# A change to a kernel

A Trainium2 kernel in raw Bass. Each change is traced through the code before it is run; then its result is given, and at the end why.

## The inputs

From the reference program:

~~~python
kernel_name = 'mk_adaln_d1_jaxref_r8_ff96c9'
~~~

The reference program's inputs, by name, type and shape:

~~~text
L0_attn_x: float32 [16, 256, 128]
L0_attn_w_q: float32 [128, 128]
L0_attn_w_k: float32 [128, 128]
L0_attn_w_v: float32 [128, 128]
L0_attn_w_o: float32 [128, 128]
L0_ffn_k0: bool [256, 512]
L0_ffn_k1: bool [512, 512]
L0_ffn_k2: bool [512, 128]
L0_ffn_s0: float32 []
L0_ffn_s1: float32 []
L0_ffn_s2: float32 []
L0_c: float32 [16, 128]
L0_wmod: float32 [128, 768]
~~~

## The kernel

This version passes the check below. Parts that the changes do not touch are left out, as marked.

~~~python
import concourse.bass as bass
from concourse import mybir
from contextlib import ExitStack
import numpy as np
BATCHES, SEQ, EMB, HEADS = 16, 256, 128, 16
HEAD_DIM = EMB // HEADS
HIDDEN = 512
LANES = 128
TILES = SEQ // LANES
PARTS = 3
PRODUCTS = [(0, 0), (0, 1), (0, 2), (1, 0), (1, 1), (2, 0)]
STACK = len(PRODUCTS) * HEAD_DIM
SCORE_ROWS = STACK + PARTS
MCOLS = PARTS * HEADS
RING = 4
QUAD = 4
EPS = 1e-5
TWO_BF16_ONES = float(np.array([0x3F803F80], np.uint32).view(np.float32)[0])
GROUP = 4
# ... lines 20 to 27 stand in the diff
    def __init__(self, turn, k):
        self.turn, self.k = turn, k
        self.slot, self.pair = k % RING, k % 2
        self.known = k if isinstance(turn, int) else None
    def plus(self, d):
        return Batch(self.turn, self.k + d)
    def exists(self):
        return self.known is None or 0 <= self.known < BATCHES
    def number(self):
        return self.turn * RING + self.k
    def count(self, each, extra):
        return self.turn * (RING * each) + (self.k * each + extra)
    def in_slot(self, each):
        return self.turn * each + (self.k // RING + 1) * each
    def capped(self, ahead):
        n = self.count(1, ahead)
        return min(n, BATCHES) if isinstance(n, int) else n
def wait(engine, sem, value):
    if not isinstance(value, int) or value > 0:
        engine.wait_ge(sem, value)
def adaln_block(nc: bass.Bass, x, wq, wk, wv, wo, rope, eye, c_t, wmod, k0, k1, k2, scales, out):
    f32, f32r, bf16, u8 = mybir.dt.float32, mybir.dt.float32r, mybir.dt.bfloat16, mybir.dt.uint8
    ALU, ACT, AX = mybir.AluOpType, mybir.ActivationFunctionType, mybir.AxisListType
    x_v = x.rearrange("b (p t) e -> p b t e", t=TILES)
    out_v = out.rearrange("b (p t) e -> p b t e", t=TILES)
    ctx = ExitStack()
    with ctx:
        def sb(name, shape, dt=f32):
            return ctx.enter_context(nc.sbuf_tensor(name, shape, dt))
        def ps(name, shape):
            return ctx.enter_context(nc.psum_tensor(name, shape, f32))
        def sem(name):
            return ctx.enter_context(nc.semaphore(name))
        X = sb("X", [LANES, BATCHES, TILES, EMB])
        WQ = sb("WQ", [EMB, 2, EMB])
        WK = sb("WK", [EMB, 2, EMB])
        WV = sb("WV", [EMB, EMB])
        WO = sb("WO", [EMB, EMB])
        ROPE = sb("ROPE", [LANES, 2, 2 * SEQ])
        EYE = sb("EYE", [LANES, LANES])
        EYEB = sb("EYEB", [LANES, LANES], bf16)
        CT = sb("CT", [EMB, BATCHES])
        SILU = sb("SILU", [EMB, 3, BATCHES])
        WMOD = sb("WMOD", [EMB, 6 * EMB])
        MOD = sb("MOD", [EMB, 6, BATCHES])
        GATE = sb("GATE", [EMB, 4, 2, BATCHES])
# ... lines 74 to 77 left out
        BN = sb("BN", [LANES, TILES, 6])
        MEANVAR = sb("MEANVAR", [LANES, 2, TILES, 2])
        CONST = sb("CONST", [LANES, 3, GROUP])
        LN = sb("LN", [LANES, 4, TILES])
        XH = sb("XH", [LANES, TILES, EMB])
        HT = sb("HT", [EMB, SEQ])
# ... lines 84 to 86 left out
        QKP = [sb(f"QKP{n}", [LANES, 2, PARTS, SEQ], bf16) for n in range(2)]
        ST = [sb(f"ST{r}", [LANES, HEADS // 2, 2, SEQ], bf16) for r in range(RING)]
        VS = [sb(f"VS{r}", [LANES, TILES, HEADS, 32]) for r in range(RING)]
        NMAX = sb("NMAX", [LANES, 2, TILES, 2, HEADS // 2])
        NREST = sb("NREST", [LANES, TILES, 2, HEADS // 2])
        NPART = sb("NPART", [LANES, TILES, LANES], bf16)
        MROW = sb("MROW", [MCOLS, SEQ], bf16)
        PT = sb("PT", [LANES, 2 * QUAD, TILES, SEQ])
        OTS = sb("OTS", [LANES, HEADS // QUAD, SEQ])
# ... lines 96 to 102 stand in the diff
        W0 = sb("W0", [EMB, HIDDEN], f32r)
        W1 = sb("W1", [LANES, BLOCKS, HIDDEN], f32r)
        W2 = sb("W2", [LANES, BLOCKS, EMB], f32r)
        FBN = sb("FBN", [LANES, GROUP, 6])
        FMV = sb("FMV", [LANES, GROUP, 2])
        FLN = sb("FLN", [LANES, 4, GROUP])
        FXH = sb("FXH", [LANES, GROUP, EMB])
        FH = sb("FH", [EMB, 2, SEQ])
        WDIFF = sb("WDIFF", [EMB, HIDDEN])
        FHHI = sb("FHHI", [EMB, 2 * SEQ], f32r)
        FHLO = sb("FHLO", [EMB, 2 * SEQ], f32r)
        HI = [sb(f"HI{n}", [LANES, BLOCKS, GROUP * LANES], f32r) for n in range(2)]
        LO = [sb(f"LO{n}", [LANES, BLOCKS, GROUP * LANES], f32r) for n in range(2)]
        FY = sb("FY", [EMB, 2, SEQ])
        OUT = sb("OUT", [LANES, GROUP, EMB])
        S1 = [ps(f"S1{n}", [LANES, TILES, SEQ]) for n in range(3)]
        S2 = [ps(f"S2{n}", [LANES, TILES, SEQ]) for n in range(2)]
# ... lines 120 to 125 stand in the diff
        x_loaded = [sem(f"x_loaded{n}") for n in range(5)]
        eye_loaded, wqk_loaded, wv_loaded, wo_loaded = sem("eye_loaded"), sem("wqk_loaded"), sem("wv_loaded"), sem("wo_loaded")
        gates_loaded, rope_loaded = sem("gates_loaded"), sem("rope_loaded")
        mod_loaded = sem("mod_loaded")
        ffn_loaded = sem("ffn_loaded")
        npart_set = sem("npart_set")
        ones_set, row_ones_set, eyeb_set = sem("ones_set"), sem("row_ones_set"), sem("eyeb_set")
        c_exp, silu_step, mod_ready, mod_step = sem("c_exp"), sem("silu_step"), sem("mod_ready"), sem("mod_step")
        bn_ready, stats_ready, ln_step, ln_ready = sem("bn_ready"), sem("stats_ready"), sem("ln_step"), sem("ln_ready")
        xhat_ready, xT_ready, hT_ready = sem("xhat_ready"), sem("xT_ready"), sem("hT_ready")
        q_ready, k_ready, v_ready, v_copied = sem("q_ready"), sem("k_ready"), sem("v_ready"), sem("v_copied")
        turned_q, turned_k, sum_ready = sem("turned_q"), sem("turned_k"), sem("sum_ready")
        part1, rest_ready, part2, part3 = sem("part1"), sem("rest_ready"), sem("part2"), sem("part3")
        stack_ready = [sem(f"stack_ready{n}") for n in range(RING)]
        mrows_ready = [sem(f"mrows_ready{n}") for n in range(RING)]
        s1_ready, max_ready, mpart_step, mparts_ready = sem("s1_ready"), sem("max_ready"), sem("mpart_step"), sem("mparts_ready")
# ... lines 142 to 149 stand in the diff
        sign_step, wdiff_ready = sem("sign_step"), sem("wdiff_ready")
        block_ready, hi_ready, lo_ready = sem("block_ready"), sem("hi_ready"), sem("lo_ready")
        y_ready, y_gated, y_back, out_ready, out_stored = (sem("y_ready"), sem("y_gated"), sem("y_back"),
                                                           sem("out_ready"), sem("out_stored"))
        STACK_DMAS = 2 * len(PRODUCTS)
        X_CHUNKS = [0, 1, 2, 4, 8, 16]
        def s1_bank(h):
            return 1 if h == HEADS - 1 else h % 3
# ... lines 158 to 163 stand in the diff
            return PA
        def x_chunk(b):
            return max(n for n in range(5) if X_CHUNKS[n] <= b)
        def layer_bank(g, layer, f):
            if layer == 0:
                f = (1, 2, 0, 1)[f] if isinstance(g, int) and g == 0 else (4, 0, 1, 2)[f]
            return FBANKS[f][:, :, :].rearrange("p a t -> p (a t)")
        block = ctx.enter_context(nc.Block())
        @block.sync
        def _(sp):
# ... lines 174 to 177 left out
            sp.dma_start(WMOD[:, 0:2 * EMB], wmod[:, 0:2 * EMB]).then_inc(mod_loaded, 16)
            sp.dma_start(EYE[:, :], eye).then_inc(eye_loaded, 16)
# ... lines 180 to 184 left out
            sp.dma_start(WMOD[:, 2 * EMB:6 * EMB], wmod[:, 2 * EMB:6 * EMB]).then_inc(gates_loaded, 16)
            sp.dma_start(SCALE[:, :], scales.to_broadcast([LANES, 3])).then_inc(gates_loaded, 16)
            load_x(2)
            sp.dma_start(WO[:, :], wo).then_inc(wo_loaded, 16)
# ... lines 189 to 193 left out
            def stack(b, parts, last):
                wait(sp, parts, b.count(1, 1))
                if b.known is not None and b.known < RING and last == 0:
                    sp.wait_ge(row_ones_set, b.known + 1)
                for j, (qp, kp) in enumerate(PRODUCTS):
                    for half in range(2 if max(qp, kp) == last else 0):
# ... lines 200 to 202 left out
            def max_rows(b):
                wait(sp, mT_copied, b.count(1, 1))
# ... lines 205 to 208 left out
            def whole_stack(b):
                for last, parts in enumerate((part1, part2, part3)):
                    stack(b, parts, last)
            def iteration(b):
                if b.plus(1).exists():
                    max_rows(b.plus(1))
                if b.plus(3).exists():
                    whole_stack(b.plus(3))
# ... lines 217 to 222 left out
            iteration(Batch(0, 0))
            with sp.Fori(0, 3) as turn:
                for j in range(RING):
                    iteration(Batch(turn, 1 + j))
            for b in range(13, BATCHES):
                iteration(Batch(0, b))
            for g in range(GROUPS):
                sp.wait_ge(out_ready, g + 1)
                sp.dma_start(out_v[:, 2 * g:2 * g + 2, :, :], OUT[:, :, :]).then_inc(out_stored, 16)
# ... lines 232 to 237 stand in the diff
                pool.memset(VS[r][:, :, :, HEAD_DIM + 1:32], 0.0)
                pool.memset(VS[r][:, :, :, HEAD_DIM:HEAD_DIM + 1], 1.0).then_inc(ones_set, 1)
            def layer_norm(b):
                wait(pool, stats_ready, b.count(1, 1))
                wait(pool, xhat_ready, b.count(1, 0))
                mv = MEANVAR[:, b.pair]
                pool.tensor_tensor(LN[:, 0, :], mv[:, :, 1], CONST[:, 1, 0:TILES], ALU.add).then_inc(ln_step, 1)
                pool.tensor_tensor(LN[:, 2, :], mv[:, :, 0], CONST[:, 2, 0:TILES], ALU.mult).then_inc(ln_step, 1)
                wait(pool, ln_step, b.count(3, 1))
                pool.tensor_tensor(LN[:, 1, :], LN[:, 0, :], CONST[:, 0, 0:TILES], ALU.pow).then_inc(ln_step, 1)
                wait(pool, ln_step, b.count(3, 3))
                pool.tensor_tensor(LN[:, 3, :], LN[:, 2, :], LN[:, 1, :], ALU.mult).then_inc(ln_ready, 1)
# ... lines 250 to 262 left out
                                   ALU.subtract).then_inc(part3, 1)
            def first_part(b):
                if b.k > 1 or b.known is None:
                    before = b.plus(-2)
                    wait(pool, stack_ready[before.slot], before.in_slot(16 * STACK_DMAS))
                wait(pool, s2_ready, b.count(HEADS, -(RING - 1) * HEADS))
                pool.tensor_tensor(QKP[b.pair][:, :, 0, :], TURNED[:, :, 0:SEQ], TURNED[:, :, SEQ:2 * SEQ],
                                   ALU.add).then_inc(part1, 1)
# ... lines 271 to 279 stand in the diff
            row_ones(0)
            pool.wait_ge(row_ones_set, 1)
            layer_norm(Batch(0, 0))
            row_ones(1)
            layer_norm(Batch(0, 1))
            constants(0)
            pool.memset(NPART[:, :, :], 0.0).then_inc(npart_set, 1)
            constants(1)
            for n in range(2):
                pool.wait_ge(turned_k, n + 1)
                first_part(Batch(0, n))
                pool.wait_ge(sum_ready, n + 1)
                pool.wait_ge(part1, n + 1)
                second_part(Batch(0, n))
                if n == 0:
                    layer_norm(Batch(0, 2))
# ... lines 296 to 301 stand in the diff
            with pool.Fori(0, 3) as turn:
                for j in range(RING):
                    iteration(Batch(turn, 1 + j))
            pool.wait_ge(ffn_loaded, 48)
            pool.wait_ge(sign_step, 5)
            pool.tensor_scalar(W1[:, :, :], U1[:, :, :], SIGN2[:, 0, 1:2], SIGN2[:, 1, 1:2],
                               ALU.mult, ALU.add).then_inc(fw_ready, 1)
            pool.tensor_scalar(W2[:, :, :], U2[:, :, :], 2.0, -1.0, ALU.mult, ALU.add).then_inc(fw_ready, 1)
            def f_norm(g):
                pool.wait_ge(f_stats, g + 1)
                if not isinstance(g, int) or g > 0:
                    pool.wait_ge(f_xhat, g)
                pool.tensor_tensor(FLN[:, 0, :], FMV[:, :, 1], CONST[:, 1, :], ALU.add).then_inc(f_ln_step, 1)
                pool.wait_ge(f_ln_step, g * 3 + 1)
                pool.tensor_tensor(FLN[:, 1, :], FLN[:, 0, :], CONST[:, 0, :], ALU.pow).then_inc(f_ln_step, 1)
                pool.wait_ge(f_ln_step, g * 3 + 2)
                pool.tensor_tensor(FLN[:, 2, :], FMV[:, :, 0], FLN[:, 1, :], ALU.mult).then_inc(f_ln_step, 1)
                pool.wait_ge(f_ln_step, g * 3 + 3)
                pool.tensor_tensor(FLN[:, 3, :], FLN[:, 2, :], CONST[:, 2, :], ALU.mult).then_inc(f_ln, 1)
            def h_low(g):
# ... lines 322 to 330 stand in the diff
        @block.scalar
        def _(act):
            act.wait_ge(mod_loaded, 32)
            act.activation(SILU[:, 0, :], CT[:, :], ACT.Exp, scale=-1.0).then_inc(c_exp, 1)
            def normalise(b):
                wait(act, ln_ready, b.count(1, 1))
                wait(act, xT_ready, b.count(1, 0))
                for t in range(TILES):
                    ins = act.activation(XH[:, t, :], X[:, at(b), t, :], ACT.Identity,
                                         bias=LN[:, 3, t:t + 1], scale=LN[:, 1, t:t + 1])
                ins.then_inc(xhat_ready, 1)
            def at(b):
                return b.known if b.known is not None else bass.ds(b.number(), 1)
            def col(tile, j, b):
                n = b.number() if b.known is None else b.known
                return tile[:, j, bass.ds(n, 1)] if b.known is None else tile[:, j, n:n + 1]
            def modulate(b):
                wait(act, xT_ready, b.count(1, 1))
                if b.known == 0:
                    act.wait_ge(mod_step, 2)
                act.activation(HT[:, :], PA[:, 0:SEQ], ACT.Identity, bias=col(MOD, 0, b),
                               scale=col(MOD, 1, b)).then_inc(hT_ready, 1)
            def copy_v(b):
                wait(act, v_ready, b.count(1, 1))
                wait(act, pv_ready, b.count(4, -4 * (RING - 1)))
                if b.known is not None and b.known < RING:
                    act.wait_ge(ones_set, b.known + 1)
                act.activation(VS[b.slot][:, :, :, 0:HEAD_DIM],
                               projection_bank(b, "v")[:, 0:SEQ].rearrange("p (t h d) -> p t h d", t=TILES, h=HEADS),
                               ACT.Copy).then_inc(v_copied, 1)
            def exps(b, h):
                wait(act, s2_ready, b.count(HEADS, h + 1))
                if h % QUAD == 0:
                    wait(act, pv_ready, b.count(4, h // QUAD - 1))
                act.activation(PT[:, h % (2 * QUAD), :, :], S2[h % 2][:, :, :], ACT.Exp).then_inc(exp_ready, 1)
            def copy_ot(b, half):
                wait(act, pv_ready, b.count(4, 2 * half + 2))
                wait(act, y_turned, b.count(2, 0))
                act.activation(OTS[:, 2 * half:2 * half + 2, :], OT[:, :, :],
                               ACT.Copy).then_inc(ot_copied, 1)
            def copy_yt(b):
                wait(act, yT_ready, b.count(1, 1))
                wait(act, o_ready, b.count(1, 0))
                act.activation(YT[:, :], PB[:, 0:SEQ], ACT.Copy).then_inc(yT_copied, 1)
            def copy_mt(b):
                wait(act, mT_ready, b.count(1, 1))
                if b.k > 0 or b.known is None:
# ... lines 378 to 389 stand in the diff
                    if b.exists():
                        exps(b, h)
                    if tail.exists():
                        if h == ACT_AT["copy_ot1"]:
# ... lines 394 to 401 stand in the diff
                        if h == ACT_AT["modulate"]:
                            modulate(prep)
                        if h == ACT_AT["copy_v"]:
                            copy_v(prep)
                    if b.exists() and h == ACT_AT["copy_ot0"]:
                        copy_ot(b, 0)
                    if b.known == BATCHES - 1 and h == FIRST_AT["turn"]:
                        f_mod(0)
                    if b.plus(1).exists() and h == ACT_AT["copy_mt"]:
                        copy_mt(b.plus(1))
            normalise(Batch(0, 0))
            for n in range(3):
                modulate(Batch(0, n))
                if n < 2:
# ... lines 416 to 421 stand in the diff
                    iteration(Batch(turn, 1 + j))
            for b in range(13, BATCHES - 1):
                iteration(Batch(0, b))
            def f_mod(g):
                act.wait_ge(f_xT, g + 1)
                if not isinstance(g, int) or g > 0:
                    act.wait_ge(f_hlo, g)
                for u in range(2):
                    n = g * 2 + u
                    c = slice(n, n + 1) if isinstance(g, int) else bass.ds(n, 1)
                    ins = act.activation(FH[:, u, :], PA[:, u * SEQ:(u + 1) * SEQ], ACT.Identity,
                                         bias=MOD[:, 3, c], scale=MOD[:, 4, c])
# ... lines 434 to 437 left out
            def f_gate(g):
# ... lines 439 to 441 left out
                for u in range(2):
                    n = g * 2 + u
                    c = slice(n, n + 1) if isinstance(g, int) else bass.ds(n, 1)
                    ins = act.activation(FY[:, u, :], PB[:, u * SEQ:(u + 1) * SEQ], ACT.Identity,
                                         scale=MOD[:, 5, c])
# ... lines 447 to 455 left out
                    for kb in range(BLOCKS):
                        f_relu(g + 1, 0, kb)
                f_gate(g)
            last = Batch(0, BATCHES - 1)
            iteration(last)
            copy_ot(last, 1)
            f_mod(1)
            f_relu(0, 1, 0)
# ... lines 464 to 470 stand in the diff
            f_gate(0)
            with act.Fori(1, GROUPS - 1) as g:
                f_group(g, True)
            f_group(GROUPS - 1, False)
        @block.vector
        def _(dve):
            def at(b):
                return b.known if b.known is not None else bass.ds(b.number(), 1)
            def statistics(b):
                if b.known is not None and b.known < 4:
                    dve.wait_ge(x_loaded[x_chunk(b.known)], 16)
                wait(dve, stats_ready, b.count(1, 0))
                wait(dve, ln_ready, b.count(1, -1))
                for t in range(TILES):
                    dve.bn_stats(BN[:, t, :], X[:, at(b), t, :]).then_inc(bn_ready, 1)
            def aggregate(b):
                for t in range(TILES):
                    ins = dve.bn_aggr(MEANVAR[:, b.pair, t, :], BN[:, t, :])
                ins.then_inc(stats_ready, 1)
            def modulation_first():
                dve.wait_ge(mod_ready, 1)
                dve.tensor_copy(MOD[:, 0, :], PB[:, 0:BATCHES]).then_inc(mod_step, 1)
                dve.tensor_scalar(MOD[:, 1, :], PB[:, BATCHES:2 * BATCHES], 1.0, None, ALU.add).then_inc(mod_step, 1)
            def modulation():
                dve.wait_ge(mod_ready, 2)
                dve.tensor_copy(MOD[:, 2:6, :], PB[:, 2 * BATCHES:6 * BATCHES].rearrange("p (j b) -> p j b", j=4)).then_inc(mod_step, 1)
                dve.wait_ge(mod_step, 3)
                dve.tensor_scalar(MOD[:, 4, :], MOD[:, 4, :], 1.0, None, ALU.add)
                dve.tensor_scalar(GATE[:, 0], MOD[:, 2:6:3, :], -1.0, None, ALU.mult)
                dve.tensor_scalar(GATE[:, 1], MOD[:, 2:6:3, :], 0.0, 2.0, ALU.is_ge, ALU.mult).then_inc(mod_step, 1)
                dve.wait_ge(mod_step, 4)
                dve.tensor_tensor(GATE[:, 2], MOD[:, 2:6:3, :], GATE[:, 0], ALU.max).then_inc(mod_step, 1)
                dve.wait_ge(mod_step, 5)
                dve.tensor_scalar(GATE[:, 3], GATE[:, 2], 0.25, None, ALU.max)
                dve.tensor_scalar(GATE[:, 0], GATE[:, 1], -1.0, None, ALU.add).then_inc(mod_step, 1)
                dve.wait_ge(mod_step, 6)
                dve.tensor_tensor(MOD[:, 2:6:3, :], GATE[:, 0], GATE[:, 3], ALU.mult).then_inc(mod_step, 1)
                dve.wait_ge(mod_step, 7)
                dve.tensor_scalar(SIGN[:, :], SCALE[:, 0:2], 0.0, 2.0, ALU.is_ge, ALU.mult).then_inc(sign_step, 1)
# ... lines 510 to 512 left out
                dve.tensor_tensor(SIZE[:, 0:2], SCALE[:, 0:2], SIGN[:, :], ALU.mult)
                dve.tensor_scalar(SIGN2[:, 0, :], SIGN[:, :], 2.0, None, ALU.mult)
                dve.tensor_scalar(SIGN2[:, 1, :], SIGN[:, :], -1.0, None, ALU.mult).then_inc(sign_step, 1)
                dve.wait_ge(sign_step, 3)
                dve.tensor_scalar(SIZE[:, 2:3], SIZE[:, 0:1], SIZE[:, 1:2], 8.0, ALU.mult, ALU.mult).then_inc(sign_step, 1)
                dve.wait_ge(sign_step, 4)
                dve.tensor_tensor(SIZE[:, 3:4], SIZE[:, 2:3], SCALE[:, 2:3], ALU.mult).then_inc(sign_step, 1)
                dve.wait_ge(sign_step, 5)
                dve.tensor_scalar(MOD[:, 5, :], MOD[:, 5, :], SIZE[:, 3:4], None, ALU.mult).then_inc(mod_step, 1)
            def turn_q(b):
                wait(dve, q_ready, b.count(1, 1))
                wait(dve, part1, b.count(1, 0))
                if b.known in (1, 2):
                    dve.wait_ge(sum_ready, b.known)
                dve.tensor_tensor(TURNED[:, 0, :], projection_bank(b, "q")[:, :], ROPE[:, 0, :], ALU.mult).then_inc(turned_q, 1)
            def turn_k(b):
                wait(dve, k_ready, b.count(1, 1))
                dve.tensor_tensor(TURNED[:, 1, :], projection_bank(b, "k")[:, :], ROPE[:, 1, :], ALU.mult).then_inc(turned_k, 1)
# ... lines 531 to 536 left out
            def split_max(b):
                wait(dve, max_ready, b.count(HEADS, HEADS))
                wait(dve, mT_ready, b.count(1, 0))
                if b.known == 0:
# ... lines 541 to 550 left out
                                  ALU.subtract).then_inc(mparts_ready, 1)
            def normalise_y(b, t):
                wait(dve, y_turned, b.count(2, t + 1))
                if t == 0:
                    wait(dve, yT_ready, b.count(1, 0))
                y = PB[:, :].rearrange("p (h c) -> p h c", c=32)
                dve.reciprocal(RDEN[:, t, :], y[:, :, HEAD_DIM]).then_inc(rden_ready, 1)
                wait(dve, rden_ready, b.count(2, t + 1))
                dve.tensor_tensor(YN[:, t, :].rearrange("p (h d) -> p h d", d=HEAD_DIM), y[:, :, 0:HEAD_DIM],
# ... lines 560 to 568 stand in the diff
                if prep.exists():
                    statistics(prep)
                for h in range(HEADS):
                    m = b.plus(1 + (h + LEAD) // HEADS)
                    if prep.exists() and h == 0:
                        wait(dve, bn_ready, prep.count(TILES, TILES))
                    if m.exists():
                        maximum(m, (h + LEAD) % HEADS)
                    if prep.exists() and h == 0:
                        aggregate(prep)
                    if tail.exists():
                        if h == DVE_AT["y0"]:
                            normalise_y(tail, 0)
                        if h == DVE_AT["y1"]:
                            normalise_y(tail, 1)
                        if h == DVE_AT["add"]:
                            add_attention(tail)
                    if prep.exists():
# ... lines 587 to 590 left out
                    if b.plus(1).exists() and h == DVE_AT["split"]:
                        split_max(b.plus(1))
                    if b.known == BATCHES - 3 and h == 6:
                        weights()
                    if b.known == BATCHES - 2:
                        if h == 2:
                            dve.wait_ge(x1_ready, 4)
# ... lines 598 to 608 left out
                    if b.known == BATCHES - 1 and h == FIRST_AT["turn"]:
                        h_high(0)
                    if b.known == BATCHES - 1 and h in FIRST_AT["blocks"]:
                        high(0, 0, FIRST_AT["blocks"].index(h))
                        low(0, 0, FIRST_AT["blocks"].index(h))
            def tile_at(g, t, n=1):
                return slice(g * GROUP + t, g * GROUP + t + n) if isinstance(g, int) else bass.ds(g * GROUP + t, n)
# ... lines 616 to 626 left out
            def f_normalise(g):
# ... lines 628 to 630 left out
                for t in range(GROUP):
                    ins = dve.tensor_scalar(FXH[:, t:t + 1, :], XF[:, tile_at(g, t), :], FLN[:, 1, t:t + 1],
                                            FLN[:, 3, t:t + 1], ALU.mult, ALU.add)
# ... lines 634 to 637 left out
            def weights():
# ... lines 639 to 642 left out
                dve.tensor_scalar(W0[:, :], WDIFF[:, :], SIGN[:, 0:1], None, ALU.mult).then_inc(fw_ready, 1)
# ... lines 644 to 650 left out
            def f_output(g):
# ... lines 652 to 654 left out
                dve.tensor_tensor(OUT[:, :, :], OT[:, :, :].rearrange("p a (t e) -> p (a t) e", e=EMB),
# ... lines 656 to 689 left out
            def measure(b):
                statistics(b)
                dve.wait_ge(bn_ready, TILES * (b.known + 1))
# ... lines 693 to 700 left out
            dve.tensor_tensor(SILU[:, 0, :], SILU[:, 2, :], CT[:, :], ALU.mult).then_inc(silu_step, 1)
# ... lines 702 to 719 left out
            dve.tensor_copy(EYEB[:, :], EYE[:, :]).then_inc(eyeb_set, 1)
# ... lines 721 to 731 left out
            for b in range(13, BATCHES - 1):
                iteration(Batch(0, b))
            last = Batch(0, BATCHES - 1)
            iteration(last)
            f_normalise(1)
            normalise_y(last, 0)
            low(0, 1, 0)
            normalise_y(last, 1)
            h_high(1)
            dve.wait_ge(x1_ready, BATCHES - 1)
# ... lines 742 to 747 left out
            add_attention(last)
            for kb in range(BLOCKS):
                low(1, 0, kb)
            dve.wait_ge(x1_ready, BATCHES)
# ... lines 752 to 757 left out
        def _(pe):
            def modulation(js):
                for j in js:
                    ins = pe.matmul(PB[:, j * BATCHES:(j + 1) * BATCHES], WMOD[:, j * EMB:(j + 1) * EMB],
                                    SILU[:, 0, :], start=True, stop=True)
                ins.then_inc(mod_ready, 1)
            pe.wait_ge(mod_loaded, 32)
            pe.wait_ge(silu_step, 3)
            modulation((0, 1))
            pe.wait_ge(eye_loaded, 16)
            def turn_x(b):
                wait(pe, xhat_ready, b.count(1, 1))
# ... lines 770 to 776 stand in the diff
            def project(b, which, w, ready, free, free_at):
                wait(pe, free, free_at)
                bank = projection_bank(b, which)
                for s in range(2):
                    ins = pe.matmul(bank[:, s * SEQ:(s + 1) * SEQ], w[:, s, :], HT[:, :], start=True, stop=True)
                ins.then_inc(ready, 1)
            def project_v(b):
                if b.known in (0, 1, 2):
                    wait(pe, v_copied, b.known)
# ... lines 786 to 788 left out
                for t in range(TILES):
# ... lines 790 to 792 left out
            def scores_for_max(b, h):
# ... lines 794 to 798 left out
                for t in range(TILES):
# ... lines 800 to 802 left out
            def turn_max(b):
                wait(pe, mparts_ready, b.count(1, 1))
                wait(pe, yT_copied, b.count(1, -1))
                if b.known == 0:
                    pe.wait_ge(mod_step, 3)
                    pe.wait_ge(eyeb_set, 1)
                for t in range(TILES):
# ... lines 810 to 812 left out
            def shifted_scores(b, h):
                base, n = 64 * (h % 2), h // 2
                if h == 0:
                    wait(pe, mrows_ready[b.slot], b.in_slot(32))
                wait(pe, exp_ready, b.count(HEADS, h - 1))
                rows = ST[b.slot][base:base + SCORE_ROWS, n, :, :]
                for t in range(TILES):
                    ins = pe.matmul(S2[h % 2][:, t, :], rows[:, 1, t * LANES:(t + 1) * LANES], rows[:, 0, :],
                                    start=True, stop=True)
# ... lines 822 to 827 stand in the diff
                for c in range(QUAD):
                    h = QUAD * quad + c
                    ins = pe.matmul(OT[32 * c:32 * c + 32, quad % 2, :], VS[b.slot][:, t, h, :],
                                    PT[:, h % (2 * QUAD), t, :], start=(t == 0), stop=(t == TILES - 1))
                if t == TILES - 1:
                    ins.then_inc(pv_ready, 1)
# ... lines 834 to 840 stand in the diff
                    ins = pe.transpose(PB[:, q * LANES:(q + 1) * LANES], OTS[:, q, t * LANES:(t + 1) * LANES], EYE[:, :])
                ins.then_inc(y_turned, 1)
            def turn_y_back(b):
                wait(pe, y_normed, b.count(2, 2))
                for t in range(TILES):
                    ins = pe.transpose(PB[:, t * LANES:(t + 1) * LANES], YN[:, t, :], EYE[:, :])
# ... lines 847 to 862 stand in the diff
                    if b.exists():
                        shifted_scores(b, h)
                    m = b.plus(1 + (h + LEAD) // HEADS)
                    if m.exists():
                        scores_for_max(m, (h + LEAD) % HEADS)
                    if tail.exists():
                        if h in (0, 1):
                            weigh_values(tail, 3, h)
                        if h == PE_AT["turn_y0"]:
                            turn_y(tail, 0)
                        if h == PE_AT["turn_y1"]:
                            turn_y(tail, 1)
                        if h == PE_AT["turn_y_back"]:
# ... lines 876 to 883 stand in the diff
                    if prep.exists():
                        if h == PE_AT["turn_x"]:
                            turn_x(prep)
                        if h == PE_AT["q"]:
                            project(prep, "q", WQ, q_ready, hT_ready, prep.count(1, 1))
                        if h == PE_AT["k"]:
                            project(prep, "k", WK, k_ready, turned_q, prep.count(1, 1))
                        if h == PE_AT["v"]:
                            project_v(prep)
                    if b.plus(1).exists() and h == PE_AT["turn_max"]:
                        turn_max(b.plus(1))
# ... lines 895 to 901 stand in the diff
                            pe.wait_ge(fw_ready, 3)
                            pe.wait_ge(f_hT, 1)
                        if h in FIRST_AT["blocks"]:
                            f_layer0(0, (FIRST_AT["blocks"].index(h),))
            def f_turn(g):
                pe.wait_ge(f_xhat, g + 1)
                if not isinstance(g, int) or g > 0:
                    pe.wait_ge(f_hT, g)
                for t in range(GROUP):
                    ins = pe.transpose(PA[:, t * LANES:(t + 1) * LANES], FXH[:, t, :], EYE[:, :])
# ... lines 912 to 935 left out
            def f_layer2(g):
                if not isinstance(g, int) or g > 0:
                    pe.wait_ge(y_gated, g)
                for kb in range(BLOCKS):
                    pe.wait_ge(lo_ready, g * 8 + (kb + 5))
                    pe.matmul(PB[:, :], W2[:, kb, :], HI[1][:, kb, :], start=(kb == 0), stop=False)
                    ins = pe.matmul(PB[:, :], W2[:, kb, :], LO[1][:, kb, :], start=False, stop=(kb == BLOCKS - 1))
                ins.then_inc(y_ready, 1)
            def f_turn_back(g):
# ... lines 945 to 947 left out
                for t in range(GROUP):
                    ins = pe.transpose(OT[:, t // 2, (t % 2) * LANES:(t % 2 + 1) * LANES],
                                       FY[:, t // 2, (t % 2) * LANES:(t % 2 + 1) * LANES], EYE[:, :])
                ins.then_inc(y_back, 1)
            def f_group(g, more):
# ... lines 953 to 961 left out
                f_layer2(g)
            for b in (Batch(0, n) for n in range(3)):
                turn_x(b)
                if b.known == 0:
                    pe.wait_ge(wqk_loaded, 32)
                if b.known == 1:
                    pe.wait_ge(gates_loaded, 32)
                    modulation((2, 3, 4, 5))
                wait(pe, turned_q, b.known)
                project(b, "q", WQ, q_ready, hT_ready, b.count(1, 1))
                project(b, "k", WK, k_ready, turned_k, b.known)
                if b.known == 0:
                    pe.wait_ge(wv_loaded, 16)
                project_v(b)
            for h in range(HEADS):
                scores_for_max(Batch(0, 0), h)
# ... lines 978 to 983 stand in the diff
                    iteration(Batch(turn, 1 + j))
            for b in range(13, BATCHES - 1):
                iteration(Batch(0, b))
            last = Batch(0, BATCHES - 1)
            iteration(last)
# ... lines 989 to 995 stand in the diff
            turn_y(last, 1)
            f_layer1(0, 1)
            turn_y_back(last)
            f_layer1(0, 2)
# ... lines 1000 to 1010 stand in the diff
            f_turn_back(GROUPS - 1)
def rope_table():
    i = np.arange(HEAD_DIM // 2, dtype=np.float32)
    rate = np.power(np.float32(10000.0), np.float32(2.0) * i / np.float32(HEAD_DIM))
    theta = np.arange(SEQ, dtype=np.float32)[:, None] * rate[None, :]
    theta = theta.astype(np.float64)
    cos, sin = np.cos(theta), np.sin(theta)
    position = np.arange(SEQ).reshape(LANES, TILES).T.reshape(-1)
    table = np.zeros((LANES, 2, 2, SEQ), np.float64)
    for p in range(LANES):
        d = p % 64 // (HEADS // 2)
        for s, scale in enumerate((1.0 / np.sqrt(HEAD_DIM), 1.0)):
            table[p, s, 0] = cos[position, d // 2] * scale
            table[p, s, 1] = sin[position, d // 2] * scale * (1 if d % 2 else -1)
    return table.reshape(LANES, 2, 2 * SEQ).astype(np.float32)
def kernel(**inputs):
# ... lines 1027 to 1029 left out
    def plain_and_swapped(w):
        w = w.reshape(HEADS // 2, 2, HEAD_DIM // 2, 2, EMB)
        both = np.stack([w, w[:, :, :, ::-1]], 0).reshape(2, HEADS // 2, 2, HEAD_DIM, EMB)
        return both.transpose(4, 0, 2, 3, 1).reshape(EMB, 2, EMB)
# ... lines 1034 to 1052 left out
    out = nc.dram_tensor("out", (BATCHES, SEQ, EMB), mybir.dt.float32, kind="ExternalOutput").ap()
# ... lines 1054 to 1056 left out
~~~

## The check

Each version is built for the chip and then run in the instruction-level simulator with its race detector on. The run must end, and the outputs must be finite and agree with the reference within bounds. A version can fail by a data race, a semaphore race, a deadlock, NaN or inf, wrong values, a read of memory that it has not written, or a refusal by the build. The simulator fills memory that was never written with NaN and refuses most reads of bytes that still belong to an earlier tile.

## Change 1, to the kernel above

~~~diff
--- before.py
+++ after.py
@@ -20,8 +20,8 @@
 GROUPS = BATCHES * TILES // GROUP
 BLOCKS = HIDDEN // LANES
 LEAD = 6
-PE_AT = dict(values=(4, 5, 8, 9, 12, 14), turn_x=4, q=6, k=8, v=10, turn_max=11, turn_y0=3, turn_y1=5, turn_y_back=8, out=13, turn_out=15)
-ACT_AT = dict(normalise=3, modulate=4, copy_v=10, copy_ot0=9, copy_ot1=1, copy_mt=11, copy_yt=8, gate=13)
+PE_AT = dict(values=(4, 5, 8, 9, 12, 14), turn_x=4, q=6, k=8, v=10, turn_max=11, turn_y0=3, turn_y1=5, turn_y_back=8, out=13)
+ACT_AT = dict(normalise=3, modulate=4, copy_v=10, copy_ot0=9, copy_ot1=1, copy_mt=11, copy_yt=8)
 FIRST_AT = dict(turn=2, blocks=(6, 7, 10, 11))
 DVE_AT = dict(y0=3, y1=5, q=6, k=8, split=9, add=15)
 class Batch:
@@ -96,7 +96,9 @@
         RDEN = sb("RDEN", [LANES, TILES, HEADS])
         YN = sb("YN", [LANES, TILES, EMB])
         YT = sb("YT", [EMB, SEQ])
-        OE = sb("OE", [EMB, SEQ])
+        ONES = sb("ONES", [LANES, LANES])
+        GA = sb("GA", [LANES, BATCHES, EMB])
+        WOG = sb("WOG", [EMB, EMB])
         U0 = sb("U0", [EMB, 2, HIDDEN], u8)
         U1 = sb("U1", [LANES, BLOCKS, HIDDEN], u8)
         U2 = sb("U2", [LANES, BLOCKS, EMB], u8)
@@ -120,6 +122,7 @@
         OT = ps("OT", [LANES, 2, SEQ])
         PA = ps("PA", [LANES, 2 * SEQ])
         PB = ps("PB", [LANES, 2 * SEQ])
+        DIAG = PT[:, 0:QUAD, :, :].rearrange("p h t s -> p (h t s)").rearrange("p (b e) -> p b e", e=EMB)
         MT_PSUM = PB[:, 0:SEQ // 2].bitcast(bf16)
         START = {"q": S2[0], "k": S2[1], "v": OT}
         FBANKS = S1 + S2
@@ -142,8 +145,8 @@
         mT_ready, mT_copied = sem("mT_ready"), sem("mT_copied")
         s2_ready, exp_ready, pv_ready, ot_copied = sem("s2_ready"), sem("exp_ready"), sem("pv_ready"), sem("ot_copied")
         y_turned, rden_ready, y_normed = sem("y_turned"), sem("rden_ready"), sem("y_normed")
-        yT_ready, yT_copied, o_ready, o_gated = sem("yT_ready"), sem("yT_copied"), sem("o_ready"), sem("o_gated")
-        o_turned, x1_ready = sem("o_turned"), sem("x1_ready")
+        yT_ready, yT_copied, o_ready, x1_ready = sem("yT_ready"), sem("yT_copied"), sem("o_ready"), sem("x1_ready")
+        diag_ready, gates_spread, ga_ready, wog_ready = sem("diag_ready"), sem("gates_spread"), sem("ga_ready"), sem("wog_ready")
         fw_ready = sem("fw_ready")
         f_bn, f_stats, f_ln_step, f_ln = sem("f_bn"), sem("f_stats"), sem("f_ln_step"), sem("f_ln")
         f_xhat, f_xT, f_hT, f_hhi, f_hlo = sem("f_xhat"), sem("f_xT"), sem("f_hT"), sem("f_hhi"), sem("f_hlo")
@@ -158,6 +161,8 @@
         def s1_bank_read(h):
             before = [g for g in range(h - HEADS, h) if s1_bank(g % HEADS) == s1_bank(h)]
             return before[-1] + 1
+        def spread_bank(n):
+            return OT[:, :, :].rearrange("p a t -> p (a t)") if n % 2 else PA[:, :]
         def projection_bank(b, which):
             if b.known in (0, 1, 2):
                 return START[which][:, :, :].rearrange("p a t -> p (a t)")
@@ -232,6 +237,7 @@
             sp.wait_ge(out_stored, 16 * GROUPS)
         @block.gpsimd
         def _(pool):
+            pool.memset(ONES[:, :], 1.0)
             for n, value in enumerate((-0.5, EPS, -1.0)):
                 pool.memset(CONST[:, n, :], value)
             def constants(r):
@@ -271,9 +277,19 @@
             def second_part(b):
                 pool.tensor_tensor(QKP[b.pair][:, :, 1, :], QK[:, :, :], QKP[b.pair][:, :, 0, :],
                                    ALU.subtract).then_inc(part2, 1)
+            def gate_weights(b):
+                if b.known == 0:
+                    pool.wait_ge(wo_loaded, 16)
+                    pool.wait_ge(ga_ready, 4)
+                wait(pool, o_ready, b.count(1, 0))
+                ga = GA[:, b.known, :] if b.known is not None else GA[:, bass.ds(b.number(), 1), :].rearrange("p o e -> p (o e)")
+                pool.tensor_tensor(WOG[:, :], WO[:, :], ga, ALU.mult).then_inc(wog_ready, 1)
             def iteration(b):
                 if b.plus(3).exists():
                     layer_norm(b.plus(3))
+                if b.plus(-1).exists():
+                    gate_weights(b.plus(-1))
+                if b.plus(3).exists():
                     rotate_and_split(b.plus(3))
             def row_ones(r):
                 pool.memset(ST[r][:, :, 1, :].bitcast(f32), TWO_BF16_ONES).then_inc(row_ones_set, 1)
@@ -296,6 +312,9 @@
                     row_ones(2)
                     constants(2)
             rotate_and_split(Batch(0, 2))
+            pool.wait_ge(mod_step, 8)
+            pool.tensor_tensor(DIAG, EYE[:, :].unsqueeze(1).to_broadcast([EMB, BATCHES, EMB]),
+                               MOD[:, 2, :].unsqueeze(2).to_broadcast([EMB, BATCHES, EMB]), ALU.mult).then_inc(diag_ready, 1)
             row_ones(3)
             constants(3)
             iteration(Batch(0, 0))
@@ -322,9 +341,14 @@
                 pool.wait_ge(f_hhi, g + 1)
                 pool.tensor_tensor(FHLO[:, :], FH[:, :, :].rearrange("p a t -> p (a t)"),
                                    FHHI[:, :].bitcast(f32), ALU.subtract).then_inc(f_hlo, 1)
-            for g in range(2):
-                f_norm(g)
-                h_low(g)
+            gate_weights(Batch(0, 12))
+            gate_weights(Batch(0, 13))
+            f_norm(0)
+            gate_weights(Batch(0, 14))
+            h_low(0)
+            f_norm(1)
+            gate_weights(Batch(0, 15))
+            h_low(1)
             with pool.Fori(2, GROUPS) as g:
                 f_norm(g)
                 h_low(g)
@@ -378,12 +402,6 @@
                     before = b.plus(-1)
                     wait(act, mrows_ready[before.slot], before.in_slot(32))
                 act.activation(MROW[:, :], MT_PSUM[0:MCOLS, :], ACT.Copy).then_inc(mT_copied, 1)
-            def gate(b):
-                wait(act, o_ready, b.count(1, 1))
-                wait(act, o_turned, b.count(1, 0))
-                if b.known == 0:
-                    act.wait_ge(mod_step, 8)
-                act.activation(OE[:, :], PA[:, 0:SEQ], ACT.Identity, scale=col(MOD, 2, b)).then_inc(o_gated, 1)
             def iteration(b):
                 tail, prep = b.plus(-1), b.plus(3)
                 for h in range(HEADS):
@@ -394,8 +412,6 @@
                             copy_ot(tail, 1)
                         if h == ACT_AT["copy_yt"]:
                             copy_yt(tail)
-                        if h == ACT_AT["gate"]:
-                            gate(tail)
                     if prep.exists():
                         if h == ACT_AT["normalise"]:
                             normalise(prep)
@@ -416,6 +432,9 @@
                     normalise(Batch(0, n + 1))
                 copy_v(Batch(0, n))
             copy_mt(Batch(0, 0))
+            for n in range(4):
+                act.wait_ge(gates_spread, n + 1)
+                act.activation(GA[:, 4 * n:4 * n + 4, :].rearrange("p b e -> p (b e)"), spread_bank(n), ACT.Copy).then_inc(ga_ready, 1)
             iteration(Batch(0, 0))
             with act.Fori(0, 3) as turn:
                 for j in range(RING):
@@ -464,7 +483,6 @@
             f_relu(0, 1, 1)
             copy_yt(last)
             f_relu(0, 1, 2)
-            gate(last)
             f_relu(0, 1, 3)
             for kb in range(BLOCKS):
                 f_relu(1, 0, kb)
@@ -560,9 +578,9 @@
                                   RDEN[:, t, :].unsqueeze(2).to_broadcast([LANES, HEADS, HEAD_DIM]),
                                   ALU.mult).then_inc(y_normed, 1)
             def add_attention(b):
-                wait(dve, o_turned, b.count(1, 1))
+                wait(dve, o_ready, b.count(1, 1))
                 xs = X[:, at(b), :, :] if b.known is not None else X[:, at(b), :, :].rearrange("p o t e -> p (o t) e")
-                dve.tensor_tensor(xs, PB[:, 0:SEQ].rearrange("p (t e) -> p t e", t=TILES), xs,
+                dve.tensor_tensor(xs, PA[:, 0:SEQ].rearrange("p (t e) -> p t e", t=TILES), xs,
                                   ALU.add).then_inc(x1_ready, 1)
             def iteration(b):
                 tail, prep = b.plus(-1), b.plus(3)
@@ -770,7 +788,9 @@
                 if b.known in (0, 1, 2):
                     wait(pe, hT_ready, b.known)
                 else:
-                    wait(pe, o_gated, b.count(1, -4))
+                    wait(pe, x1_ready, b.count(1, -4))
+                    if b.known == 3:
+                        pe.wait_ge(ga_ready, 4)
                 for t in range(TILES):
                     ins = pe.transpose(PA[:, t * LANES:(t + 1) * LANES], XH[:, t, :], EYE[:, :])
                 ins.then_inc(xT_ready, 1)
@@ -822,6 +842,8 @@
                 ins.then_inc(s2_ready, 1)
             def weigh_values(b, quad, t):
                 if t == 0:
+                    if b.known == 0 and quad == 0:
+                        pe.wait_ge(ga_ready, 4)
                     wait(pe, exp_ready, b.count(HEADS, QUAD * quad + QUAD))
                     wait(pe, v_copied, 3 if b.known == 0 else b.count(1, 1))
                     wait(pe, ot_copied, b.count(2, quad // 2))
@@ -834,7 +856,7 @@
             def turn_y(b, t):
                 if t == 0:
                     wait(pe, ot_copied, b.count(2, 2))
-                    wait(pe, x1_ready, b.count(1, 0))
+                    wait(pe, mT_copied, b.capped(2))
                 else:
                     wait(pe, y_normed, b.count(2, 1))
                 for q in range(HEADS // QUAD):
@@ -847,16 +869,12 @@
                 ins.then_inc(yT_ready, 1)
             def project_out(b):
                 wait(pe, yT_copied, b.count(1, 1))
+                wait(pe, wog_ready, b.count(1, 1))
                 wait(pe, v_copied, b.capped(5))
-                if b.known == 0:
-                    pe.wait_ge(wo_loaded, 16)
-                pe.matmul(PA[:, 0:SEQ], WO[:, :], YT[:, :], start=True, stop=True).then_inc(o_ready, 1)
-            def turn_out(b):
-                wait(pe, o_gated, b.count(1, 1))
-                wait(pe, mT_copied, b.capped(3))
                 for t in range(TILES):
-                    ins = pe.transpose(PB[:, t * LANES:(t + 1) * LANES], OE[:, t * LANES:(t + 1) * LANES], EYE[:, :])
-                ins.then_inc(o_turned, 1)
+                    ins = pe.matmul(PA[:, t * LANES:(t + 1) * LANES], YT[:, t * LANES:(t + 1) * LANES], WOG[:, :],
+                                    start=True, stop=True)
+                ins.then_inc(o_ready, 1)
             def iteration(b):
                 tail, prep = b.plus(-1), b.plus(3)
                 for h in range(HEADS):
@@ -876,8 +894,6 @@
                             turn_y_back(tail)
                         if h == PE_AT["out"]:
                             project_out(tail)
-                        if h == PE_AT["turn_out"]:
-                            turn_out(tail)
                     if b.exists() and h in PE_AT["values"]:
                         step = PE_AT["values"].index(h)
                         weigh_values(b, step // TILES, step % TILES)
@@ -895,7 +911,7 @@
                     if b.known == BATCHES - 1:
                         if h == FIRST_AT["turn"]:
                             pe.wait_ge(v_copied, BATCHES)
-                            pe.wait_ge(o_gated, BATCHES - 2)
+                            pe.wait_ge(x1_ready, BATCHES - 1)
                             f_turn(0)
                         if h == FIRST_AT["blocks"][0]:
                             pe.wait_ge(max_ready, HEADS * BATCHES)
@@ -978,6 +994,14 @@
             turn_max(Batch(0, 0))
             for h in range(LEAD):
                 scores_for_max(Batch(0, 1), h)
+            pe.wait_ge(diag_ready, 1)
+            for n in range(4):
+                if n == 1:
+                    pe.wait_ge(v_copied, 3)
+                if n > 1:
+                    pe.wait_ge(ga_ready, n - 1)
+                pe.matmul(spread_bank(n), ONES[:, :], DIAG[:, 4 * n:4 * n + 4, :].rearrange("p b e -> p (b e)"),
+                          start=True, stop=True).then_inc(gates_spread, 1)
             iteration(Batch(0, 0))
             with pe.Fori(0, 3) as turn:
                 for j in range(RING):
@@ -989,7 +1013,7 @@
             weigh_values(last, 3, 0)
             weigh_values(last, 3, 1)
             pe.wait_ge(exp_ready, HEADS * BATCHES)
-            pe.wait_ge(o_gated, BATCHES - 1)
+            pe.wait_ge(x1_ready, BATCHES - 1)
             f_turn(1)
             turn_y(last, 0)
             f_layer1(0, 0)
@@ -1000,11 +1024,9 @@
             pe.wait_ge(f_hT, 2)
             project_out(last)
             f_layer1(0, 3)
-            turn_out(last)
             f_layer0(1)
+            f_layer2(0)
             pe.wait_ge(x1_ready, BATCHES)
-            f_layer2(0)
-            pe.wait_ge(o_gated, BATCHES)
             with pe.Fori(1, GROUPS - 1) as g:
                 f_group(g, True)
             f_group(GROUPS - 1, False)
~~~

### Trace

**Step 1. Diff, hunk by hunk.**
- `PE_AT`/`ACT_AT`: `turn_out` and `gate` removed.
- SBUF: OE (1 KiB) out; ONES, WOG (0.5 KiB each) and GA (8 KiB) in.
- `DIAG`: a view of `PT[:, 0:QUAD]`.
- Semaphores: `o_gated`, `o_turned` out; `diag_ready`, `gates_spread`, `ga_ready`, `wog_ready` in.
- `spread_bank`: PA for even n, OT for odd n.
- Pool: ONES memset, `gate_weights`, DIAG product, reordered tail around `f_norm`/`h_low`.
- Scalar: `gate` removed, four GA copies before `iteration(Batch(0, 0))`.
- Vector: `add_attention` waits `o_ready` and reads PA instead of PB.
- PE: `turn_x`, `weigh_values`, `turn_y`, `project_out` waits changed; `turn_out` gone; spread matmuls added; two `o_gated` waits before `f_turn` become `x1_ready, BATCHES - 1`; tail order of `f_layer2(0)` changed.

**Step 2. DIAG shape and writers.** PT[:, 0:4] holds 4*2*256 = 2048 fp32, which is 16*128, so the view fits. Pool writes it after `mod_step` 8. The vector increments give 2 from `modulation_first`, then 3, 4, 5, 6, 7, 8, and MOD[:, 2] is written at 7. EYE was awaited by PE before `modulation((2, 3, 4, 5))`, whose `mod_ready` leads to `mod_step` 3, so EYE is ordered too. Does `exps(0, 0)` overwrite DIAG early? Scalar waits `gates_spread` 4 before its iteration 0, so all four reads are over.

**Step 3. Spread matmuls.** Each is [128,128] by [128,512] fp32 into one 2 KiB bank, which is legal. n=0 uses PA: batch 2's `modulate` has been read, since PE waited `hT_ready` 3 in `project`. n=1 uses OT after `v_copied` 3. n=2 needs `ga_ready` 1, n=3 needs `ga_ready` 2. Column (b, e) receives gate e of batch b in every lane. ONES is an earlier Pool memset, behind `diag_ready`. Afterwards PA is guarded by `b.known == 3` in `turn_x`, which iteration 0 does reach, and OT by `b.known == 0 and quad == 0`, also reached.

**Step 4. Arithmetic.** Formerly PA[e, s] = sum of WO[k, e] YT[k, s], scaled by gate e, then transposed. Now PA[s, e] = sum of YT[k, s] * WO[k, e] * gate e. This is the same product, already in X's layout. The vector add has one PSUM input, PA, and one SBUF input.

**Step 5. Is `b.known == 0` ever true in `gate_weights`?** Pool's iteration 0 passes Batch(0, -1), which does not exist. Batch 0 comes from the loop as Batch(turn, 0), with known None. The waits on `wo_loaded` and `ga_ready` are therefore never emitted. For GA, `layer_norm(Batch(turn, 4))` waits `xhat_ready` 4, which scalar raises in iteration 0 after the four GA copies; the Trainium skill calls that queue strict FIFO, so GA is ordered. For WO, no printed wait now covers the load. The old PE wait in `project_out` had the same unreachable condition, and several load and wait lines are left out. This remains a possible race, not a certain one; the skill's DMA page denies FIFO completion.

**Step 6. WOG reuse.** `gate_weights(b)` waits `o_ready` b and `project_out(b)` waits `wog_ready` b+1. For b=5: Pool in iteration 6 needs `o_ready` 5, from `project_out(4)` in PE iteration 5. No cycle, no overlap.

**Step 7. PB.** `turn_y(b, 0)` in iteration b+1 follows `turn_max(b+1)` from iteration b. Its reader is `copy_mt(b+1)`, giving `mT_copied` b+2, matching `capped(2)`. `turn_max(b+1)` in iteration b waits `yT_copied` b, covering batch b-1. PB stays ordered.

**Step 8. PA in the steady state.** Iteration i does `turn_x(i+3)` at h=4 and `project_out(i-1)` at h=13. The wait is `x1_ready` (i+3)-4 = i-1, meaning batches 0 to i-2 have been added. Batch i-2 is added by vector in iteration i-1 at h=15. For i=1 the value is 0; for i=6 it is 5. Both are satisfiable before PE's own h=13.

**Step 9. The wait before `f_turn(0)`.** The code is inside `if b.known == BATCHES - 1`, at `h == FIRST_AT["turn"]`, so iteration 15, h=2:
`pe.wait_ge(x1_ready, BATCHES - 1)`, that is 15. What raises `x1_ready`? Only `add_attention`, once per batch. Batch n is the tail of iteration n+1 and is added at vector h=15. After iteration 14 the count covers batches 0 to 13, so it is 14. The fifteenth increment is `add_attention(14)`, in vector iteration 15 at h=15.

Can that add run while PE stands at h=2? It begins with `wait(dve, o_ready, b.count(1, 1))`, which for batch 14 is `o_ready` 15. The fifteenth `o_ready` comes from `project_out(14)`, called on PE for tail 14 in iteration 15 at `h == PE_AT["out"]` = 13. PE is in order and its sequencer is held at h=2. So PE waits on vector and vector waits on a later PE instruction. Vector even stops sooner, at `normalise_y(14, 0)` at h=3 or at maxima lacking scores only if those are missing.

**Step 10. Correction and cross-check.** There is no batch 15 maximum gap to settle in step 9: at iteration 15, `m` exists only while (h+6)//16 is 0... b.plus(1) is batch 16 for h below 10, so no maxima remain. Vector stops in the tail-14 work: `turn_y(14, 0)` is PE h=3, after the blocked h=2. The removed line asked `o_gated` 14, meaning batches 0 to 13, which iteration 14 supplies. The new constant is one larger on a counter with the same per-batch schedule. Vector's own `dve.wait_ge(x1_ready, BATCHES - 1)` after `iteration(last)` is consistent with 15 being reached only at the end of iteration 15.

**Step 11. The remaining places.** The later PE wait of 15 before `f_turn(1)` sits after iteration 15 and would be satisfiable. In Pool's tail, `gate_weights(14)` needs `o_ready` 14 from PE iteration 14, and `gate_weights(15)` needs `o_ready` 15 from iteration 15 h=13; the former is met, the latter is not reached. The final `f_layer2(0)` before `x1_ready` 16 uses PB, whose last attention reader is `copy_yt(last)`, already implied by `project_out(last)`.

**Step 12. Weighing.** The circular wait in step 9 is independent of timing: PE at iteration 15, h=2 needs the add of batch 14, which needs PE's h=13. The WO load of step 5 is only a possible race, with deciding lines unseen. The forecast is that the run stops with the engines waiting on each other.

Verdict before the run: it deadlocks (chance of passing: 3 in 100).

### Result

The version deadlocked.

~~~text
DeadlockException: Deadlock detected!
simulate(): machine quiescent with 10 timeline(s) still parked — deadlock:
  Core 0: DVE waits for ACT, ACT waits for PE, PE waits for DVE.
  The program has branches, so an instruction said to be still to come may never run.
  Core 0: DVE is stuck at I-2341 (TensorCopy, kernel.py:655): f_hT (Sem175) is 0 and must be >= 1. ACT I-1297 (Activation, kernel.py:451) would add 1, but comes 1 instruction after I-1296, where ACT is stuck; 2 more instructions would add to it.
  Core 0: ACT is stuck at I-1296 (Activation, kernel.py:451): f_xT (Sem174) is 0 and must be >= 1. PE I-4156 (Matmult, kernel.py:927) would add 1, but comes 4 instructions after I-4152, where PE is stuck; 2 more instructions would add to it.
  Core 0: PE is stuck at I-4152 (EventSemaphore, just before kernel.py:927): x1_ready (Sem163) is 14 and must be >= 15. DVE I-2368 (TensorTensor, kernel.py:583) would add 1, but comes 14 instructions after I-2341, where DVE is stuck; 1 more instruction would add to it.
  Core 0: PL is stuck at I-537 (TensorTensor, kernel.py:342): f_hhi (Sem176) is 0 and must be >= 1. DVE I-2341 (TensorCopy, kernel.py:655) would add 1, but DVE is stuck at it; 3 mor
~~~

## Trying a fix

Step 9 found it: PE is parked on `x1_ready` at 14, needing 15; DVE I-2341, ACT I-1296 and the cut PL line follow. The repair must ask for 14, protecting PA's last reader. Step 5's never-emitted `wo_loaded` and `ga_ready` waits also move before Pool's loop.

~~~diff
--- before.py
+++ after.py
@@ -279,7 +279,4 @@
                                    ALU.subtract).then_inc(part2, 1)
             def gate_weights(b):
-                if b.known == 0:
-                    pool.wait_ge(wo_loaded, 16)
-                    pool.wait_ge(ga_ready, 4)
                 wait(pool, o_ready, b.count(1, 0))
                 ga = GA[:, b.known, :] if b.known is not None else GA[:, bass.ds(b.number(), 1), :].rearrange("p o e -> p (o e)")
@@ -319,4 +316,6 @@
             constants(3)
             iteration(Batch(0, 0))
+            pool.wait_ge(wo_loaded, 16)
+            pool.wait_ge(ga_ready, 4)
             with pool.Fori(0, 3) as turn:
                 for j in range(RING):
@@ -912,5 +911,5 @@
                         if h == FIRST_AT["turn"]:
                             pe.wait_ge(v_copied, BATCHES)
-                            pe.wait_ge(x1_ready, BATCHES - 1)
+                            pe.wait_ge(x1_ready, BATCHES - 2)
                             f_turn(0)
                         if h == FIRST_AT["blocks"][0]:
~~~

Fourteen adds include batch 13, the last reader of PA before `f_turn(0)`, and all come from iteration 14. `project_out(14)` then follows the `f_hT` wait, so PA stays ordered. The Pool waits need only the WO load and Scalar's GA copies, which follow the DIAG product and precede Scalar's iteration 0. The remaining risk is the tail, where `gate_weights` interleaves with left-out `f_` lines and an order not yet run could hide another fault; traced through the printed lines it closes. Chance of passing: 87 in 100.

The patched version passed the check.

The pass confirms that asking for 14 ends the circle, so the patch cures the fault. The fourteen adds do not all come from iteration 14: they come one each from iterations 1 to 14, and iteration 14 gives the last. The `x1_ready` line keeps the change whole. Whether `wo_loaded` is needed rests on left-out lines, and the `ga_ready` wait adds nothing to the order that step 5 gives through `xhat_ready`. The patched version was not run on a chip.

## Why change 1 failed

A wait must not need an increment that depends on later work of the waiting engine. The rule follows from the in-order engines, and the placement of `add_attention` and `project_out` in the code makes this wait break it. Before the change, `pe.wait_ge(o_gated, BATCHES - 2)` protected PA with a count that iteration 14 completes. A chip would hang too, since the semaphore values form the circle; the Trainium skill's page "Debugging Trainium Hangs" lists unsatisfiable waits as a cause.

The trace in hindsight. The forecast was right. Step 9 decided it, with the count 14 against 15 and the in-order PE.

Step 9 is false in "Vector even stops sooner, at `normalise_y(14, 0)` at h=3", and step 10 in "Vector stops in the tail-14 work". Vector stops before that, on `f_hT`, likely in `h_high(0)`, which is called at h=2. The reported circle therefore closes through `f_xT` and `f_hT`, which need the `f_turn(0)` right behind PE's wait; the circle through `project_out(14)` that step 9 gives is there too, but is not the one that Vector met first. Step 10 is also false in "`m` exists only while (h+6)//16 is 0": in iteration 15 `m` is batch 16 or 17 and never exists.

Step 5's WO doubt rests partly on left-out load lines. The patched version waits for `wo_loaded` before Pool's loop, so its pass does not show whether the failing version had a race there. The pass supports steps 2, 3 and 6 to 8 as far as the simulator reaches.

To carry over. When a wait is given another semaphore or another count, recount how many increments can exist at that exact iteration and slot, and follow the next increment back to see whether it needs later work of the waiting engine.
